# A change to a kernel

A Trainium2 kernel in raw Bass. Each change is traced through the code before it is run; then its result is given, and at the end why.

## The inputs

From the reference program:

~~~python
kernel_name = 'mk_seq_postln_d2_jaxref_r8_a2d4ea'
~~~

The reference program's inputs, by name, type and shape:

~~~text
L0_attn_x: float32 [8, 256, 256]
L0_attn_W_in: float32 [1024, 256]
L0_attn_conv_w: float32 [512, 1, 4]
L0_attn_conv_b: float32 [512]
L0_attn_W_out: float32 [256, 512]
L0_attn_W_mlp1: float32 [1024, 256]
L0_attn_W_mlp2: float32 [256, 1024]
L0_ffn_gate_w: float32 [32, 256]
L0_ffn_Wg: float32 [32, 256, 96]
L0_ffn_Wu: float32 [32, 256, 96]
L0_ffn_Wd: float32 [32, 96, 256]
L0_ffn_cWg: float32 [16, 256, 128]
L0_ffn_cWu: float32 [16, 256, 128]
L0_ffn_cWd: float32 [16, 128, 256]
L1_attn_Wq: float32 [256, 2048]
L1_attn_bq: float32 [2048]
L1_attn_Wk: float32 [256, 512]
L1_attn_bk: float32 [512]
L1_attn_Wv: float32 [256, 512]
L1_attn_bv: float32 [512]
L1_attn_Wo: float32 [2048, 256]
L1_attn_bo: float32 [256]
L1_ffn_gate_weight: float32 [16, 256]
L1_ffn_gate_up_weights: float32 [16, 352, 256]
L1_ffn_down_weights: float32 [16, 256, 176]
L1_ffn_shared_gate_up: float32 [704, 256]
L1_ffn_shared_down: float32 [256, 352]
~~~

## The kernel

This version passes the check below. Parts that the changes do not touch are left out, as marked.

~~~python
from contextlib import ExitStack
import numpy as np
import concourse.bass as bass
from concourse import mybir
ALU = mybir.AluOpType
ACT = mybir.ActivationFunctionType
AX_X = mybir.AxisListType.X
F32 = mybir.dt.float32
F32R = mybir.dt.float32r
BF16 = mybir.dt.bfloat16
U32 = mybir.dt.uint32
U16 = mybir.dt.uint16
P = 128
D = 256
DC = D // P
N_TOK = 8 * 256
SEQ = 256
BLK = 512
N_BLK = N_TOK // BLK
BPH = 2
N_HALF = N_BLK // BPH
TT = BLK // P
D_IN = 512
CT = D_IN // P
TAPS = 4
D_MLP = 4 * D
MT = D_MLP // P
# ... lines 28 to 34 left out
NE = 32
SMALL = 0.05
HEADS, DH, KV = 16, 128, 4
GRP = HEADS // KV
# ... lines 39 to 42 left out
def build_program(nc, xT, w_mix, conv_wb, gw0, gw1, moe_w, sel, w_att, att_b, ident_d, outT):
    with ExitStack() as keep:
# ... lines 45 to 49 left out
        xh = sb("xh", [P, DC, N_TOK], F32R)
        xl = sb("xl", [P, DC, N_TOK], F32R)
        ident = sb("ident", [P, P])
        ident_r = sb("ident_r", [P, P], F32R)
# ... lines 54 to 68 left out
        HT = BPH * TT
# ... lines 70 to 83 left out
        W_ATT = DC * HEADS * DH + 2 * DC * KV * DH + HEADS * D
        NR = 3
# ... lines 86 to 94 left out
        atth = sb("atth", [P, W_ATT], F32R)
        attl = sb("attl", [P, W_ATT], F32R)
# ... lines 97 to 129 left out
        with ExitStack() as phase:
            stack.append(phase)
            xbh = sb("xbh", [P, DC, BLK], F32R)
            xbl = sb("xbl", [P, DC, BLK], F32R)
# ... lines 134 to 137 left out
            vh = sb("vh", [P, TT, KV * DH], F32R)
            vl = sb("vl", [P, TT, KV * DH], F32R)
# ... lines 140 to 147 left out
        ps = keep.enter_context(nc.psum_tensor("ps", [P, 8, BLK], F32))
        STAT = 7
        def f32(ap):
            return ap.bitcast(F32)
        def cols(b):
            return bass.ds(b * BLK, BLK)
# ... lines 154 to 164 left out
        n_in = sem("n_in")
        n_pow = sem("n_pow")
        n_bc = sem("n_bc")
        n_x = sem("n_x")
        r_hh = sem("r_hh")
        r_hl = sem("r_hl")
        l_r = sem("l_r")
        l_sum = sem("l_sum")
        l_mean = sem("l_mean")
        l_xc = sem("l_xc")
        l_xh = sem("l_xh")
        l_xl = sem("l_xl")
# ... lines 177 to 195 left out
        g_lg = sem("g_lg")
# ... lines 197 to 217 left out
        xb_in = sem("xb_in")
        q_mm = sem("q_mm")
        k_mm = sem("k_mm")
        v_mm = sem("v_mm")
        q_hi = sem("q_hi")
        q_lo = sem("q_lo")
        k_hi = sem("k_hi")
        k_lo = sem("k_lo")
        v_hi = sem("v_hi")
        v_lo = sem("v_lo")
# ... lines 228 to 235 left out
        t_lo = sem("t_lo")
        o_mm = sem("o_mm")
        o_hi = sem("o_hi")
        o_lo = sem("o_lo")
        y_mm = sem("y_mm")
        store = sem("store")
        R1, R2, LN = "first", "second", "layer"
# ... lines 243 to 246 left out
        rank = {norm: n for n, norm in enumerate(order)}
        r_rank = {norm: n for n, norm in enumerate(x for x in order if x[0] != LN)}
        LN_OFF = rank[(LN, N_BLK)] - N_BLK
        def ln_rank(k):
            return rank[(LN, k)] if isinstance(k, int) else k + LN_OFF
        def r_of(k):
            if not isinstance(k, int):
                return ln_r[0]
            return ln_r[{2 * N_BLK - 2: 1, 2 * N_BLK - 1: 0}.get(k, 0 if 2 * N_BLK <= k < 3 * N_BLK else k % 2)]
        ROUTE_AFTER = {0: ln_rank(N_BLK - 2) + 1, 1: ln_rank(N_BLK - 1) + 1, 2: ln_rank(3 * N_BLK - 3) + 1, 3: ln_rank(3 * N_BLK - 1) + 1}
# ... lines 257 to 262 stand in the diff
        o_in, o_out, o_m1 = 0, DC * 2 * D_IN, DC * 2 * D_IN + CT * D
        o_m2 = o_m1 + DC * D_MLP
        def pair(hi, lo, o, n=P):
            return hi[:, o:o + n], lo[:, o:o + n]
        def w_in_t(c, ot):
            return pair(mixh, mixl, o_in + c * 2 * D_IN + ot * P)
        def w_out_t(c, m):
            return pair(mixh, mixl, o_out + c * D + m * P)
        def w_m1_t(c, j):
            return pair(mixh, mixl, o_m1 + c * D_MLP + j * P)
        def w_m2_t(c, m):
            return pair(mixh, mixl, o_m2 + c * D + m * P)
        o_q, o_k = 0, DC * HEADS * DH
        o_v = o_k + DC * KV * DH
        o_o = o_v + DC * KV * DH
        def w_q_t(c, h):
# ... lines 279 to 286 stand in the diff
            n = 0
            for (ah_, al_), (bh_, bl_) in terms:
                for a, b in ((ah_, bh_), (ah_, bl_), (al_, bh_)):
                    mm = nc.tensor.matmul(out, a, b, start=first and n == 0, stop=last and n == 3 * len(terms) - 1,
                                          skip_group_check=True)
                    n += 1
            return mm
# ... lines 294 to 297 left out
        def _(sp):
            def mix_load(c):
                if c >= 2:
                    sp.wait_ge(mix_lo, c - 1)
                sp.dma_start(ln_r[c % 2][:].rearrange("p a b -> p (a b)"), w_mix[:, c * RAWW:(c + 1) * RAWW]).then_inc(mix_in[c % 2], 16)
            def x_load(dst, b, done):
                sp.dma_start(dst[:], xT[:, :, b * BLK:(b + 1) * BLK]).then_inc(done, 16)
# ... lines 305 to 307 left out
            sp.dma_start(ident[:], ident_d).then_inc(const_in, 16)
            sp.dma_start(convw[:], conv_wb).then_inc(const_in, 16)
            sp.dma_start(attb[:], att_b).then_inc(const_in, 16)
            sp.dma_start(gwr[:, 0], gw0).then_inc(const_in, 16)
            sp.dma_start(gwr[:, 1], gw1).then_inc(const_in, 16)
            mix_load(2)
            x_load(a_xr, 0, axr_in)
            sp.wait_ge(n_x, rank[(R1, 0)] + 1)
# ... lines 316 to 318 left out
            for b in range(1, N_BLK):
                if b + 1 < N_BLK:
                    sp.wait_ge(n_x, rank[(R1, b)] + 1)
                    x_load(a_x, b + 1, ax_in)
                sp.wait_ge(l_r, b)
                x_load(a_xr, b, axr_in)
            def att_load(c, r):
                if not isinstance(c, int):
                    sp.wait_ge(att_lo, c - 1)
                sp.dma_start(raw[r][:], w_att[:, bass.ds(c * RAWW, RAWW)]).then_inc(att_in[r], 16)
            def tile_loads(g, t, s, first=False):
                if not first:
                    sp.wait_ge(w_lo, g - 1)
                sp.dma_start(wraw[s][:], moe_w[t]).then_inc(w_in[s], 16)
                if not first:
                    sp.wait_ge(e_c, BPH * (g - 1))
                sp.dma_start(selt[s][:].bitcast(U16), sel[t]).then_inc(sel_in[s], 16)
            sp.wait_ge(m2_mm, N_BLK * MT)
            sp.wait_ge(m1_lo, N_BLK * MT)
            sp.wait_ge(l_r, N_BLK)
            for half in range(N_HALF):
                for s in range(2):
                    tile_loads(half * TILES_0 + s, s, s, first=half == 0)
# ... lines 342 to 344 left out
                def pairs(first, end, chunks):
                    with sp.Fori(first, end) as i:
                        for s in range(2):
                            tile_loads(half * TILES_0 + 2 * i + s, sp.snap(2 * i + s), s)
# ... lines 349 to 351 left out
                if half == 0:
                    pairs(1, N_RAW_C // 2, True)
                    pairs(N_RAW_C // 2, TILES_0 // 2, False)
                else:
                    pairs(1, TILES_0 // 2, False)
# ... lines 357 to 363 stand in the diff
            sp.wait_ge(y_mm, N_BLK * HEADS)
            for half in range(N_HALF):
                g0 = first_tile(True, half)
                for s in range(2):
                    tile_loads(g0 + s, TILES_0 + s, (g0 + s) % 2, first=half == 0)
                with sp.Fori(1, TILES_1 // 2) as i:
                    for s in range(2):
                        tile_loads(g0 + 2 * i + s, sp.snap(TILES_0 + 2 * i + s), (g0 + s) % 2)
                tile_loads(g0 + TILES_1 - 1, TILES_0 + TILES_1 - 1, (g0 + TILES_1 - 1) % 2)
            for b in range(N_BLK):
                sp.wait_ge(n_x, ln_rank(3 * N_BLK + b) + 1)
                sp.dma_start(outT[:, :, b * BLK:(b + 1) * BLK], r_of(3 * N_BLK + b)[:]).then_inc(store, 16)
            sp.wait_ge(store, 16 * N_BLK)
        @block.gpsimd
        def _(pool):
# ... lines 379 to 381 left out
            def norm_pow(n):
                pool.wait_ge(n_in, n + 1)
                nc.gpsimd.tensor_tensor(n_powb[:], n_inb[:], half_c[:].broadcast_to([P, TT]), ALU.pow).then_inc(n_pow, 1)
            def norm(n):
                norm_sum(n)
                norm_pow(n)
            def ln_sum(k):
                pool.wait_ge(l_r, k + 1)
                pool.wait_ge(n_stat, ln_rank(k))
                nc.gpsimd.tensor_tensor(n_sumb[:], r_of(k)[:, 0], r_of(k)[:, 1], ALU.add).then_inc(l_sum, 1)
            def ln(k):
                ln_sum(k)
                norm(ln_rank(k))
            def y_low(b, ct):
# ... lines 396 to 398 left out
                nc.gpsimd.tensor_tensor(yl[:, ct], yt[:], f32(yh[:, ct]), ALU.subtract).then_inc(y_lo, 1)
            pool.wait_ge(const_ready, 7)
            norm(rank[(R1, 0)])
            norm(rank[(R1, 1)])
# ... lines 403 to 418 left out
            def tile_split(g, s, first=False):
# ... lines 420 to 424 left out
                nc.gpsimd.tensor_tensor(wl[s][:], wraw[s][:], f32(wh[s][:]), ALU.subtract).then_inc(w_lo, 1)
            def att_split(c, r):
                pool.wait_ge(att_in[r], 8 * (c - r) + 16)
                at = bass.ds(c * RAWW, RAWW)
                pool_round(atth[:, at], raw[r][:]).then_inc(att_hi, 1)
                pool.wait_ge(att_hi, c + 1)
                nc.gpsimd.tensor_tensor(attl[:, at], raw[r][:], f32(atth[:, at]), ALU.subtract).then_inc(att_lo, 1)
# ... lines 432 to 470 left out
        def _(act):
            def mix_split_hi(c):
                act.wait_ge(mix_in[c % 2], 16 * (c // 2 + 1))
                nc.scalar.copy(mixh[:, c * RAWW:(c + 1) * RAWW], ln_r[c % 2][:].rearrange("p a b -> p (a b)")).then_inc(mix_hi, 1)
# ... lines 475 to 478 left out
            def rms_hi(i, b):
                act.wait_ge(n_x, rank[(i, b)] + 1)
# ... lines 481 to 485 left out
                nc.scalar.copy(hh[w][:], n_sqb[:]).then_inc(r_hh, 1)
# ... lines 487 to 495 left out
            def ln_sq(k):
                act.wait_ge(l_xc, k + 1)
                norm_sq(ln_rank(k), r_of(k))
            def ln_hi(k, b):
                act.wait_ge(n_x, ln_rank(k) + 1)
                nc.scalar.copy(xh[:, :, cols(b)], r_of(k)[:]).then_inc(l_xh, 1)
            def xp_out(b, ct):
                act.wait_ge(xp_mm, b * CT + ct + 1)
                nc.scalar.copy(xp[ct % 2][:, :, TAPS - 1:], ps[:, 4 + ct % 2].rearrange("p (a t) -> p a t", a=2)).then_inc(xp_ev, 1)
# ... lines 505 to 510 left out
            def y_high(b, ct):
# ... lines 512 to 514 left out
                nc.scalar.copy(yh[:, ct], yt[:]).then_inc(y_hi, 1)
# ... lines 516 to 520 left out
            def routing_act(u):
                act.wait_ge(g_dif, u + 1)
                nc.scalar.activation(ex[:], ex[:], ACT.Exp).then_inc(g_exp, 1)
                if u < N_HALF:
                    nc.scalar.activation(sc[:], lg[:], ACT.Exp, scale=-1.0).then_inc(g_exp, 1)
# ... lines 526 to 529 left out
            nc.scalar.copy(gwh[:], gwr[:]).then_inc(const_ready, 1)
            nc.scalar.copy(ident_r[:], ident[:]).then_inc(const_ready, 1)
            nc.scalar.copy(ident_b[:], ident[:]).then_inc(const_ready, 1)
            rms_hi(R1, 0)
            for b in range(-1, N_BLK):
# ... lines 535 to 573 left out
                else:
                    for j in range(MT):
# ... lines 576 to 584 left out
                        if b == N_BLK - 1 and j == 1:
                            routing_act(0)
# ... lines 587 to 589 left out
            def step_hi(n, q):
                act.wait_ge(e_t2, n + 1)
                nc.scalar.copy(ah[q][:], t2[q][:]).then_inc(e_ah, 1)
# ... lines 593 to 598 left out
            def sums_out(k0, done):
                act.wait_ge(e_dn, done)
                for q in range(BPH):
                    nc.scalar.copy(r_of(k0 + q)[:], ps[:, 2 * q:2 * q + 2]).then_inc(l_r, 1)
            def experts(phase_d, half):
                g0 = first_tile(phase_d, half)
                due = due_norms(phase_d, half)
                def between(i):
                    k = due[i // 4]
                    if i % 4 == 1:
                        ln_sq(k)
                    if i % 4 == 3 and k < 3 * N_BLK:
                        ln_hi(k, k % N_BLK)
# ... lines 612 to 617 left out
                for s in range(2):
                    tile_act(g0 + 2 * last_pair + s,
                             (lambda i: routing_act(2 * phase_d + 1) if i == 1 else None) if half == 0 else None, 2 * s)
# ... lines 621 to 623 left out
                    with act.Fori(TILES_L // 2, TILES_0 // 2) as i:
                        for s in range(2):
                            tile_act(g0 + 2 * i + s)
                if phase_d and half:
                    act.wait_ge(store, 16 * BPH)
                k0 = (3 if phase_d else 1) * N_BLK + half * BPH
# ... lines 630 to 637 stand in the diff
            def head_exp(b, h):
                act.wait_ge(s_neg, b * HEADS + h + 1)
                for t in range(TT):
                    nc.scalar.activation(pr[h % 2][:, t], ps[:, 2 + t // 2, (t % 2) * SEQ:(t % 2 + 1) * SEQ], ACT.Exp,
                                         bias=smx[h % 2][:, t:t + 1], scale=SCALE,
                                         accum_out=ssum[h % 2][:, t:t + 1]).then_inc(s_exp, 1)
            def head_t(b, h):
                act.wait_ge(t_mm, b * HEADS + h + 1)
                nc.scalar.copy(pth[:], ps[:, 4:6].rearrange("p a (k q) -> p a k q", k=2)).then_inc(t_hi, 1)
            def head_o(b, h):
                act.wait_ge(o_mm, b * HEADS + h + 1)
                nc.scalar.activation(oh[:], ps[:, 7], ACT.Identity, bias=attb[:, HEADS + KV + h // GRP:HEADS + KV + h // GRP + 1]).then_inc(o_hi, 1)
# ... lines 650 to 675 stand in the diff
                ln_sq(k)
        @block.vector
        def _(dve):
            nc.vector.memset(mean_w[:], 1.0 / D).then_inc(const_ready, 1)
            nc.vector.memset(half_c[:], -0.5).then_inc(const_ready, 1)
# ... lines 681 to 686 left out
            def mix_split_lo(c):
                dve.wait_ge(mix_hi, c + 1)
                o = c * RAWW
                nc.vector.tensor_tensor(mixl[:, o:o + RAWW], ln_r[c % 2][:].rearrange("p a b -> p (a b)"),
                                        f32(mixh[:, o:o + RAWW]), ALU.subtract).then_inc(mix_lo, 1)
            def norm_floor(n, layer):
                dve.wait_ge(n_stat, n + 1)
                if layer:
                    nc.vector.tensor_scalar(n_inb[:], ps[:, STAT, 0:TT], EPS, None, ALU.add).then_inc(n_in, 1)
                else:
                    nc.vector.tensor_scalar(n_inb[:], ps[:, STAT, 0:TT], TINY, None, ALU.max).then_inc(n_in, 1)
            def stat_bc():
                return ps[:, STAT:STAT + 1].broadcast_to([P, DC, BLK])
            def rms_mul(i, b):
                dve.wait_ge(n_bc, rank[(i, b)] + 1)
                x = a_x if i == R1 else a_x1
                nc.vector.tensor_tensor(n_sqb[:], x[:], stat_bc(), ALU.mult).then_inc(n_x, 1)
            def rms_lo(i, b):
                dve.wait_ge(r_hh, r_rank[(i, b)] + 1)
                w = 0 if i == R1 else 1
                nc.vector.tensor_tensor(hl[w][:], n_sqb[:], f32(hh[w][:]), ALU.subtract).then_inc(r_hl, 1)
            def ln_center(k):
                dve.wait_ge(l_mean, k + 1)
                nc.vector.tensor_tensor(r_of(k)[:], r_of(k)[:], stat_bc(), ALU.subtract).then_inc(l_xc, 1)
            def ln_mul(k):
                dve.wait_ge(n_bc, ln_rank(k) + 1)
                nc.vector.tensor_tensor(r_of(k)[:], r_of(k)[:], stat_bc(), ALU.mult).then_inc(n_x, 1)
            def ln_lo(k, b):
                dve.wait_ge(l_xh, k + 1)
                nc.vector.tensor_tensor(xl[:, :, cols(b)], r_of(k)[:], f32(xh[:, :, cols(b)]), ALU.subtract).then_inc(l_xl, 1)
# ... lines 717 to 732 left out
            def relu_lo(b, j):
                dve.wait_ge(m1_hi, b * MT + j + 1)
                nc.vector.scalar_tensor_tensor(out=rl[:, j % NR], in0=ps[:, 4 + j % 3], scalar=0.0, in1=f32(rh[:, j % NR]),
                                               op0=ALU.max, op1=ALU.subtract).then_inc(m1_lo, 1)
            def advance(table, n=1000):
                for _ in range(n):
                    if next(table, None) is None:
                        return
# ... lines 741 to 743 left out
            def routing_dve(u):
# ... lines 745 to 752 left out
                nc.vector.tensor_copy(lg[:, :, 0:ne], ps[:, STAT, 0:HT * ne].rearrange("p (t e) -> p t e", t=HT)).then_inc(g_lg, 1)
# ... lines 754 to 757 left out
                dve.wait_ge(g_lg, u + 1)
# ... lines 759 to 761 left out
                nc.vector.tensor_tensor(ex[:], lg[:], bc(lmx[:]), ALU.subtract).then_inc(g_dif, 1)
# ... lines 763 to 850 left out
            nc.vector.tensor_tensor(gwl[:], gwr[:], f32(gwh[:]), ALU.subtract).then_inc(gwl_ready, 1)
# ... lines 852 to 854 left out
            for b in range(-1, N_BLK):
                nxt = b + 1 < N_BLK
                if b >= 1:
                    dve.wait_ge(m2_mm, b * MT)
                    dve.wait_ge(x01_done, b)
                    nc.vector.tensor_tensor(r_of(b - 1)[:], ps[:, 2:4], a_xr[:], ALU.add).then_inc(l_r, 1)
# ... lines 861 to 871 left out
                if b == N_BLK - 1:
                    table = routing_dve(0)
# ... lines 874 to 903 left out
                else:
                    for j in range(MT):
# ... lines 906 to 915 left out
                        if b == N_BLK - 1:
                            advance(table, 2 if j < 2 else 7)
            dve.wait_ge(m2_mm, N_BLK * MT)
            dve.wait_ge(x01_done, N_BLK)
            nc.vector.tensor_tensor(r_of(N_BLK - 1)[:], ps[:, 2:4], a_xr[:], ALU.add).then_inc(l_r, 1)
            advance(table)
            routing_table(0)
            def tile_dve(g, between=None, i0=0):
                for q in range(BPH):
# ... lines 925 to 932 left out
                    nc.vector.tensor_tensor(al[q][:], t2[q][:], f32(ah[q][:]), ALU.subtract).then_inc(e_al, 1)
                    if between:
                        between(i0 + q)
            def experts(phase_d, half):
                g0 = first_tile(phase_d, half)
                due = due_norms(phase_d, half)
                def between(i):
                    k = due[i // 4]
                    if i % 4 == 0:
                        ln_center(k)
                    if i % 4 == 1:
                        norm_floor(ln_rank(k), True)
                    if i % 4 == 2:
                        ln_mul(k)
                    if i % 4 == 3 and k < 3 * N_BLK:
                        ln_lo(k, k % N_BLK)
# ... lines 949 to 954 left out
                table = routing_dve(2 * phase_d + 1) if half == 0 else None
                for s in range(2):
                    tile_dve(g0 + 2 * last_pair + s, (lambda i: advance(table, 12 if i else 3)) if table else None, 2 * s)
                if table:
                    advance(table)
                    routing_table(2 * phase_d + 1)
                if phase_d:
                    tile_dve(g0 + TILES_1 - 1)
                else:
                    with dve.Fori(TILES_L // 2, TILES_0 // 2) as i:
                        for s in range(2):
# ... lines 966 to 976 stand in the diff
                                               op0=ALU.add, op1=ALU.subtract).then_inc(q_lo, 1)
            def head_max(b, h):
                dve.wait_ge(s_mm, b * HEADS + h + 1)
                nc.vector.reduce_max(smx[h % 2][:], ps[:, 2:4].rearrange("p a (k q) -> p (a k) q", k=2), AX_X).then_inc(s_max, 1)
                dve.wait_ge(s_max, b * HEADS + h + 1)
                nc.vector.tensor_scalar(smx[h % 2][:], smx[h % 2][:], -SCALE, None, ALU.mult).then_inc(s_neg, 1)
            def head_norm(b, h):
                dve.wait_ge(s_exp, (b * HEADS + h + 1) * TT)
                nc.vector.reciprocal(ssum[h % 2][:], ssum[h % 2][:]).then_inc(s_inv, 1)
                dve.wait_ge(s_inv, b * HEADS + h + 1)
                nc.vector.tensor_tensor(pr[h % 2][:], pr[h % 2][:], ssum[h % 2][:, :, None].broadcast_to([P, TT, SEQ]), ALU.mult).then_inc(s_prob, 1)
            def head_t(b, h):
                dve.wait_ge(t_hi, b * HEADS + h + 1)
                nc.vector.tensor_tensor(ptl[:].rearrange("p a k q -> p a (k q)"), ps[:, 4:6], f32(pth[:]).rearrange("p a k q -> p a (k q)"), ALU.subtract).then_inc(t_lo, 1)
            def head_o(b, h):
                dve.wait_ge(o_hi, b * HEADS + h + 1)
                nc.vector.scalar_tensor_tensor(out=ol[:], in0=ps[:, 7], scalar=attb[:, HEADS + KV + h // GRP:HEADS + KV + h // GRP + 1], in1=f32(oh[:]),
                                               op0=ALU.add, op1=ALU.subtract).then_inc(o_lo, 1)
            def kv_k(b, k):
# ... lines 996 to 1028 stand in the diff
                ln_center(k)
                norm_floor(ln_rank(k), True)
                ln_mul(k)
        @block.tensor
        def _(pe):
            def norm_stat(n):
                pe.wait_ge(n_sum, n + 1)
                if not isinstance(n, int) or n:
                    pe.wait_ge(n_x, n)
                for t in range(TT):
                    mm = nc.tensor.matmul(ps[:, STAT, t:t + 1], n_sumb[:, t * P:(t + 1) * P], mean_w[:, 0:1], start=True, stop=True,
                                          skip_group_check=True)
                mm.then_inc(n_stat, 1)
            def norm_bc(n):
                pe.wait_ge(n_pow, n + 1)
                for t in range(TT):
                    mm = nc.tensor.matmul(ps[:, STAT, t * P:(t + 1) * P], n_powb[:, t:t + 1].broadcast_to([P, P]), ident[:],
                                          start=True, stop=True, skip_group_check=True)
                mm.then_inc(n_bc, 1)
            def ln_mean(k):
                pe.wait_ge(l_sum, k + 1)
                pe.wait_ge(n_x, ln_rank(k))
                nc.tensor.matmul(ps[:, STAT], mean_w[:], n_sumb[:], start=True, stop=True).then_inc(l_mean, 1)
            def project(b, ct, kind):
# ... lines 1053 to 1060 left out
                product(ps[:, bank], [(w_in_t(c, kind * CT + ct), (hh[0][:, c], hl[0][:, c])) for c in range(DC)])\
                    .then_inc(z_mm if kind else xp_mm, 1)
            def mix_product(b, ct):
# ... lines 1064 to 1066 left out
                for m in range(DC):
                    mm = product(ps[:, m], [(w_out_t(ct, m), (yh[:, ct], yl[:, ct]))], first=ct == 0, last=ct == CT - 1)
                if ct == CT - 1:
                    mm.then_inc(mix_out, 1)
            def mlp_up(b, j):
# ... lines 1072 to 1078 left out
                product(ps[:, 4 + j % 3], [(w_m1_t(c, j), (hh[1][:, c], hl[1][:, c])) for c in range(DC)]).then_inc(m1_mm, 1)
            def mlp_down(b, j):
                pe.wait_ge(m1_lo, b * MT + j + 1)
                if b and j == 0:
                    pe.wait_ge(l_r, b)
                for m in range(DC):
                    mm = product(ps[:, 2 + m], [(w_m2_t(j, m), (rh[:, j % NR], rl[:, j % NR]))], first=j == 0, last=j == MT - 1)
                mm.then_inc(m2_mm, 1)
            def routing_logits(u):
                layer, half = divmod(u, N_HALF)
                ne = E0 if layer == 0 else E1
                last = {0: N_BLK - 2, 1: N_BLK, 2: 3 * N_BLK - 2, 3: 3 * N_BLK}[u]
                pe.wait_ge(gwl_ready, 1)
                pe.wait_ge(l_xl, last)
                pe.wait_ge(n_x, ROUTE_AFTER[u])
                for t in range(HT):
                    tok = slice(half * HT * P + t * P, half * HT * P + (t + 1) * P)
                    mm = product(ps[:, STAT, t * ne:(t + 1) * ne],
                                 [((xh[:, c, tok], xl[:, c, tok]), (gwh[:, layer, c, 0:ne], gwl[:, layer, c, 0:ne])) for c in range(DC)])
                mm.then_inc(g_mm, 1)
# ... lines 1099 to 1103 left out
            for b in range(-1, N_BLK):
# ... lines 1105 to 1133 left out
                if b == N_BLK - 1:
                    pe.wait_ge(g_lg, 1)
# ... lines 1136 to 1154 left out
            def routing_transposes(u, i):
# ... lines 1156 to 1158 left out
                for t in range(HT):
                    mm = nc.tensor.transpose(ps[0:3 * NE, STAT].bitcast(BF16)[:, t * P:(t + 1) * P],
                                             cpart[i][:, t].rearrange("p a e -> p (a e)"), ident_b[:])
                mm.then_inc(g_tr, 1)
            def seed(half, q):
                tok = slice((half * BPH + q) * BLK, (half * BPH + q + 1) * BLK)
# ... lines 1165 to 1167 left out
            def down(n, s, q):
                pe.wait_ge(e_al, n + 1)
                for m in range(DC):
                    o = 2 * D + m * P
                    mm = product(ps[:, 2 * q + m], [(pair(wh[s], wl[s], o), (ah[q][:], al[q][:]))], first=False, last=True)
                mm.then_inc(e_dn, 1)
            def tile_pe(g, s, half, table, first=False, before=None, after=None, i0=0):
                pe.wait_ge(w_lo, g + 1)
                for q in range(BPH):
                    n = BPH * g + q
                    tok = slice((half * BPH + q) * BLK, (half * BPH + q + 1) * BLK)
                    if before:
                        before(i0 + q)
                    for bank, o, freed, done in ((4, 0, e_sg, e_g), (5, D, e_t1, e_u)):
                        if not isinstance(n, int) or n >= 1:
                            pe.wait_ge(freed, n)
                        product(ps[:, bank], [(pair(wh[s], wl[s], o + c * P), (xh[:, c, tok], xl[:, c, tok])) for c in range(DC)])\
                            .then_inc(done, 1)
                    if after:
                        after(i0 + q)
                    if not (first and q == 0):
                        down(n - 1, s if q else 1 - s, 1 - q)
                    if not isinstance(n, int) or n >= 1:
# ... lines 1191 to 1193 left out
                    nc.tensor.matmul(ps[:, 6], selt[s][:], cwt[table][:, half, q * BLK:(q + 1) * BLK], start=True, stop=True).then_inc(e_c, 1)
            def experts(phase_d, half):
# ... lines 1196 to 1198 left out
                def before(i):
                    if i % 4 == 2:
                        norm_bc(ln_rank(due[i // 4]))
                def after(i):
                    if i % 4 == 0:
                        ln_mean(due[i // 4])
                    if i % 4 == 1:
                        norm_stat(ln_rank(due[i // 4]))
                    if i == 1:
                        pe.wait_ge(l_r, k0)
                        for q in range(BPH):
                            seed(half, q)
                pe.wait_ge(g_cwt, {(0, 0): 2, (0, 1): 4, (1, 0): 5, (1, 1): 6}[(phase_d, half)])
                for s in range(2 * len(due)):
                    tile_pe(g0 + s, (g0 + s) % 2, half, 0, first=s == 0, before=before, after=after, i0=2 * s)
# ... lines 1214 to 1217 left out
                def route(i):
                    if i == 0:
                        routing_logits(2 * phase_d + 1)
                for s in range(2):
                    tile_pe(g0 + 2 * last_pair + s, (g0 + s) % 2, half, 0, before=route if half == 0 else None, i0=2 * s)
# ... lines 1223 to 1230 left out
                        for s in range(2):
                            tile_pe(g0 + 2 * i + s, s, half, 1)
                    down(BPH * (g0 + TILES_0) - 1, 1, 1)
            for t in range(2):
                routing_transposes(0, t)
# ... lines 1236 to 1253 stand in the diff
                    sq = slice((t // 2) * SEQ, (t // 2 + 1) * SEQ)
                    mm = product(ps[:, 2 + t // 2, (t % 2) * SEQ:(t % 2 + 1) * SEQ],
                                 [((qh[h % 2][:, t * P:(t + 1) * P], ql[h % 2][:, t * P:(t + 1) * P]), (kh[k][:, sq], kl[k][:, sq]))])
# ... lines 1257 to 1263 stand in the diff
                        for qt in range(2):
                            mm = nc.tensor.transpose(ps[:, 4 + a, kt * SEQ + qt * P:kt * SEQ + (qt + 1) * P],
                                                     pr[h % 2][:, 2 * a + qt, kt * P:(kt + 1) * P], ident[:])
# ... lines 1267 to 1274 stand in the diff
                                 [((vh[:, 2 * a + kt, kc], vl[:, 2 * a + kt, kc]), (pth[:, a, kt], ptl[:, a, kt])) for kt in range(2)])
                mm.then_inc(o_mm, 1)
            def head_y(b, h):
# ... lines 1278 to 1323 stand in the diff
            for k in range(4 * N_BLK - BPH, 4 * N_BLK):
                ln_mean(k)
                norm_stat(ln_rank(k))
# ... lines 1327 to 1359 stand in the diff
def _tiles(gate, up, down, n_tiles):
    hidden = gate.shape[0]
    out = np.zeros((n_tiles, P, 3, D), gate.dtype)
    for w, which in ((gate, 0), (up, 1), (down, 2)):
        full = np.zeros((n_tiles * P, D), w.dtype)
# ... lines 1365 to 1430 left out
~~~

## The check

Each version is built for the chip and then run in the instruction-level simulator with its race detector on. The run must end, and the outputs must be finite and agree with the reference within bounds. A version can fail by a data race, a semaphore race, a deadlock, NaN or inf, wrong values, a read of memory that it has not written, or a refusal by the build. The simulator fills memory that was never written with NaN and refuses most reads of bytes that still belong to an earlier tile.

## Change 1, to the kernel above

~~~diff
--- before.py
+++ after.py
@@ -257,6 +257,16 @@
         def due_norms(phase_d, half):
             k0 = (3 if phase_d else 1) * N_BLK
             return [k0, k0 + 1] if half else [k0 - 1]
+        def att_norms(b):
+            if isinstance(b, int) and b == 0:
+                k = 2 * N_BLK - 2
+                return {3: k, 8: k + 1}, {4: k, 11: k + 1}, {7: k, 12: k + 1}
+            k = b + 2 * N_BLK - 1
+            return {3: k}, {4: k}, {7: k}
+        def att_norm_block(b, h):
+            if isinstance(b, int) and b == 0:
+                return N_BLK - 2 if h < 10 else N_BLK - 1
+            return b - 1
         RAWW = 1024
         N_RAW_A = W_MIX // RAWW
         N_RAW_C = W_ATT // RAWW
@@ -279,8 +289,8 @@
             return pair(atth, attl, o_q + c * HEADS * DH + h * DH)
         def w_k_t(c, k):
             return pair(atth, attl, o_k + c * KV * DH + k * DH)
-        def w_v_t(c):
-            return pair(atth, attl, o_v + c * KV * DH, KV * DH)
+        def w_v_t(c, g):
+            return pair(atth, attl, o_v + c * KV * DH + g * DH)
         def w_o_t(h, m):
             return pair(atth, attl, o_o + h * D + m * P)
         def product(out, terms, first=True, last=True):
@@ -357,7 +367,7 @@
             sp.wait_ge(e_dn, BPH * N_HALF * TILES_0)
             for b in range(N_BLK):
                 if b:
-                    sp.wait_ge(q_mm, b * HEADS)
+                    sp.wait_ge(v_mm, b * KV)
                 sp.wait_ge(l_xl, N_BLK + b + 1)
                 sp.dma_start(f32(xbh[:]), f32(xh[:, :, b * BLK:(b + 1) * BLK])).then_inc(xb_in, 16)
                 sp.dma_start(f32(xbl[:]), f32(xl[:, :, b * BLK:(b + 1) * BLK])).then_inc(xb_in, 16)
@@ -630,8 +640,6 @@
                 sums_out(k0, BPH * (g0 + (TILES_1 if phase_d else TILES_0)))
             for half in range(N_HALF):
                 experts(False, half)
-            ln_sq(2 * N_BLK - 2)
-            ln_hi(2 * N_BLK - 2, N_BLK - 2)
             def head_q(b, h):
                 act.wait_ge(q_mm, b * HEADS + h + 1)
                 nc.scalar.activation(qh[h % 2][:], ps[:, 6], ACT.Identity, bias=attb[:, h:h + 1]).then_inc(q_hi, 1)
@@ -650,26 +658,28 @@
             def kv_k(b, k):
                 act.wait_ge(k_mm, b * KV + k + 1)
                 nc.scalar.activation(kh[k % 2][:], ps[:, 6], ACT.Identity, bias=attb[:, HEADS + k:HEADS + k + 1]).then_inc(k_hi, 1)
-            def attention(b, last):
-                for t in range(TT):
-                    act.wait_ge(v_mm, b * TT + t + 1)
-                    nc.scalar.copy(vh[:, t], ps[:, 2 + t]).then_inc(v_hi, 1)
-                def side(h):
-                    if h == -3:
-                        ln_sq(b + 2 * N_BLK - 1)
-                    if h == 0:
-                        ln_hi(b + 2 * N_BLK - 1, (N_BLK - 1 if isinstance(b, int) and b == 0 else b - 1))
-                    if last and h == 4:
-                        routing_act(2)
-                att_schedule(b, k=kv_k, q=head_q, exp=head_exp, t=head_t, o=head_o, side=side)
+            def value(b, g, h):
+                act.wait_ge(v_mm, b * KV + g + 1)
+                nc.scalar.copy(vh[:, :, g * DH:(g + 1) * DH], ps[:, 6].rearrange("p (t d) -> p t d", t=TT)).then_inc(v_hi, 1)
+            def att_sums(b):
                 act.wait_ge(y_mm, b * HEADS + HEADS)
                 for m in range(DC):
                     ins = nc.scalar.activation(ln_r[0][:, m], ps[:, m], ACT.Identity, bias=attb[:, HEADS + 2 * KV + m:HEADS + 2 * KV + m + 1])
                 ins.then_inc(l_r, 1)
-            attention(0, False)
+            def attention(b, first=False, last=False):
+                mean, _, factor = att_norms(b)
+                def side(h):
+                    if h in mean:
+                        ln_sq(mean[h])
+                    if h in factor:
+                        ln_hi(factor[h], att_norm_block(b, h))
+                    if last and h == 4:
+                        routing_act(2)
+                att_schedule(b, first, last, k=kv_k, v=value, q=head_q, exp=head_exp, sums=att_sums, t=head_t, o=head_o, end=side)
+            attention(0, first=True)
             with act.Fori(1, N_BLK - 1) as b:
-                attention(b, False)
-            attention(N_BLK - 1, True)
+                attention(b)
+            attention(N_BLK - 1, last=True)
             for half in range(N_HALF):
                 experts(True, half)
             for k in range(4 * N_BLK - BPH, 4 * N_BLK):
@@ -966,11 +976,6 @@
                             tile_dve(g0 + 2 * i + s)
             for half in range(N_HALF):
                 experts(False, half)
-            k = 2 * N_BLK - 2
-            ln_center(k)
-            norm_floor(ln_rank(k), True)
-            ln_mul(k)
-            ln_lo(k, k % N_BLK)
             def head_q(b, h):
                 dve.wait_ge(q_hi, b * HEADS + h + 1)
                 nc.vector.scalar_tensor_tensor(out=ql[h % 2][:], in0=ps[:, 6], scalar=attb[:, h:h + 1], in1=f32(qh[h % 2][:]),
@@ -996,33 +1001,35 @@
                 dve.wait_ge(k_hi, b * KV + k + 1)
                 nc.vector.scalar_tensor_tensor(out=kl[k % 2][:], in0=ps[:, 6], scalar=attb[:, HEADS + k:HEADS + k + 1], in1=f32(kh[k % 2][:]),
                                                op0=ALU.add, op1=ALU.subtract).then_inc(k_lo, 1)
-            def attention(b, last):
-                k = b + 2 * N_BLK - 1
+            def value(b, g, h):
+                dve.wait_ge(v_hi, b * KV + g + 1)
+                kc = slice(g * DH, (g + 1) * DH)
+                nc.vector.tensor_tensor(vl[:, :, kc], ps[:, 6].rearrange("p (t d) -> p t d", t=TT), f32(vh[:, :, kc]), ALU.subtract).then_inc(v_lo, 1)
+            def attention(b, first=False, last=False):
+                mean, var, factor = att_norms(b)
                 table = routing_dve(2) if last else None
-                if last:
-                    advance(table, 1)
-                for t in range(TT):
-                    dve.wait_ge(v_hi, b * TT + t + 1)
-                    nc.vector.tensor_tensor(vl[:, t], ps[:, 2 + t], f32(vh[:, t]), ALU.subtract).then_inc(v_lo, 1)
-                    if t == 1:
-                        ln_center(k)
                 def side(h):
-                    if h == -3:
-                        norm_floor(ln_rank(k), True)
-                    if h == -2:
-                        ln_mul(k)
-                    if h == 0:
-                        ln_lo(k, (N_BLK - 1 if isinstance(b, int) and b == 0 else b - 1))
-                    if last and 3 <= h < HEADS:
+                    if h - 1 in factor:
+                        ln_lo(factor[h - 1], att_norm_block(b, h - 1))
+                    if h in mean:
+                        ln_center(mean[h])
+                    if h in var:
+                        norm_floor(ln_rank(var[h]), True)
+                    if h in factor:
+                        ln_mul(factor[h])
+                    if last and h == 0:
+                        advance(table, 1)
+                def end(h):
+                    if last and h >= 3:
                         advance(table, 2 if h < 5 else 4)
-                att_schedule(b, k=kv_k, q=head_q, mx=head_max, norm=head_norm, t=head_t, o=head_o, side=side)
+                att_schedule(b, first, last, k=kv_k, v=value, q=head_q, mx=head_max, norm=head_norm, before=side, t=head_t, o=head_o, end=end)
                 if last:
                     advance(table)
                     routing_table(2)
-            attention(0, False)
+            attention(0, first=True)
             with dve.Fori(1, N_BLK - 1) as b:
-                attention(b, False)
-            attention(N_BLK - 1, True)
+                attention(b)
+            attention(N_BLK - 1, last=True)
             for half in range(N_HALF):
                 experts(True, half)
             for k in range(4 * N_BLK - BPH, 4 * N_BLK):
@@ -1236,18 +1243,23 @@
             for half in range(N_HALF):
                 experts(0, half)
             def kv_k(b, k):
-                if k:
+                if k or not isinstance(b, int) or b:
                     pe.wait_ge(q_lo, b * HEADS + k * GRP)
-                product(ps[:, 6], [(w_k_t(c, k), (xbh[:, c], xbl[:, c])) for c in range(DC)]).then_inc(k_mm, 1)
-            def head_q(b, h):
-                if h % GRP == 0:
-                    pe.wait_ge(k_lo, b * KV + h // GRP + 1)
-                else:
-                    pe.wait_ge(q_lo, b * HEADS + h)
-                product(ps[:, 6], [(w_q_t(c, h), (xbh[:, c], xbl[:, c])) for c in range(DC)]).then_inc(q_mm, 1)
+                product(ps[:, 6], [(w_k_t(c, k), (xh[:, c, cols(b)], xl[:, c, cols(b)])) for c in range(DC)]).then_inc(k_mm, 1)
+            def value(b, g, bank_free):
+                bank_free()
+                if g == 0:
+                    pe.wait_ge(xb_in, b * 32 + 32)
+                for t in range(TT):
+                    tok = slice(t * P, (t + 1) * P)
+                    mm = product(ps[:, 6, t * DH:(t + 1) * DH], [((xbh[:, c, tok], xbl[:, c, tok]), w_v_t(c, g)) for c in range(DC)])
+                mm.then_inc(v_mm, 1)
+            def head_q(b, h, bank_free):
+                bank_free()
+                product(ps[:, 6], [(w_q_t(c, h), (xh[:, c, cols(b)], xl[:, c, cols(b)])) for c in range(DC)]).then_inc(q_mm, 1)
             def head_s(b, h):
                 pe.wait_ge(q_lo, b * HEADS + h + 1)
-                if h:
+                if h or not isinstance(b, int) or b:
                     pe.wait_ge(s_exp, (b * HEADS + h) * TT)
                 k = (h // GRP) % 2
                 for t in range(TT):
@@ -1257,7 +1269,7 @@
                 mm.then_inc(s_mm, 1)
             def head_t(b, h):
                 pe.wait_ge(s_prob, b * HEADS + h + 1)
-                if h:
+                if h or not isinstance(b, int) or b:
                     pe.wait_ge(t_lo, b * HEADS + h)
                 for a in range(2):
                     for kt in range(2):
@@ -1267,8 +1279,10 @@
                 mm.then_inc(t_mm, 1)
             def head_o(b, h):
                 pe.wait_ge(t_lo, b * HEADS + h + 1)
-                if h:
+                if h or not isinstance(b, int) or b:
                     pe.wait_ge(o_lo, b * HEADS + h)
+                if h % GRP == 0:
+                    pe.wait_ge(v_lo, b * KV + h // GRP + 1)
                 kc = slice((h // GRP) * DH, (h // GRP + 1) * DH)
                 for a in range(2):
                     mm = product(ps[:, 7, a * SEQ:(a + 1) * SEQ],
@@ -1278,46 +1292,60 @@
                 if h == 0:
                     pe.wait_ge(l_r, b + 2 * N_BLK)
                     for m in range(DC):
-                        nc.tensor.matmul(ps[:, m], ident_r[:], xbh[:, m], start=True, stop=False, skip_group_check=True)
-                        nc.tensor.matmul(ps[:, m], ident_r[:], xbl[:, m], start=False, stop=False, skip_group_check=True)
+                        nc.tensor.matmul(ps[:, m], ident_r[:], xh[:, m, cols(b)], start=True, stop=False, skip_group_check=True)
+                        nc.tensor.matmul(ps[:, m], ident_r[:], xl[:, m, cols(b)], start=False, stop=False, skip_group_check=True)
                 pe.wait_ge(o_lo, b * HEADS + h + 1)
                 for m in range(DC):
                     mm = product(ps[:, m], [(w_o_t(h, m), (oh[:], ol[:]))], first=False, last=h == HEADS - 1)
                 mm.then_inc(y_mm, 1)
-            def attention(b, last):
-                k = b + 2 * N_BLK - 1
-                if last:
-                    routing_logits(2)
-                pe.wait_ge(xb_in, b * 32 + 32)
-                if not isinstance(b, int) or b:
-                    pe.wait_ge(t_lo, b * HEADS)
-                else:
-                    pe.wait_ge(l_r, 2 * N_BLK)
-                for t in range(TT):
-                    if t == 2:
-                        if last:
-                            pe.wait_ge(g_lg, 3)
-                        ln_mean(k)
-                    tok = slice(t * P, (t + 1) * P)
-                    product(ps[:, 2 + t], [((xbh[:, c, tok], xbl[:, c, tok]), w_v_t(c)) for c in range(DC)]).then_inc(v_mm, 1)
+            def attention(b, first=False, last=False):
+                mean, var, factor = att_norms(b)
                 def side(h):
-                    if h == -3:
-                        norm_stat(ln_rank(k))
-                        pe.wait_ge(v_lo, b * TT + TT)
-                    if h == -2:
-                        norm_bc(ln_rank(k))
-                    if h == -1:
-                        pe.wait_ge(n_x, ln_rank(k) + 1)
-                att_schedule(b, k=kv_k, q=head_q, s=head_s, t=head_t, o=head_o, y=head_y, side=side)
+                    if h in mean or h in var or h in factor or (last and h == 0):
+                        pe.wait_ge(o_lo, b * HEADS + h)
+                    if h in mean:
+                        ln_mean(mean[h])
+                    if h in var:
+                        norm_stat(ln_rank(var[h]))
+                    if h in factor:
+                        norm_bc(ln_rank(factor[h]))
+                    if last and h == 0:
+                        routing_logits(2)
+                def sums(b, h):
+                    if h in mean:
+                        pe.wait_ge(l_xc, mean[h] + 1)
+                    if h in var:
+                        pe.wait_ge(n_in, ln_rank(var[h]) + 1)
+                    if h in factor:
+                        pe.wait_ge(n_x, ln_rank(factor[h]) + 1)
+                    if last and h == 0:
+                        pe.wait_ge(g_lg, 3)
+                    head_o(b, h)
+                def after(done, n):
+                    return lambda: pe.wait_ge(done, n)
+                def query(bq, h):
+                    if h % GRP == 0:
+                        free = after(k_lo, bq * KV + h // GRP + 1)
+                    elif h % GRP == 2 and not (first and bq is b and h == 2) and not (last and h >= 10):
+                        free = after(v_lo, bq * KV + {2: 3, 6: 4, 10: 5, 14: 6}[h])
+                    else:
+                        free = after(q_lo, bq * HEADS + h)
+                    head_q(bq, h, free)
+                def values(bv, g, h):
+                    if h >= 0:
+                        free = after(q_lo, b * HEADS + h + 4)
+                    else:
+                        free = after(v_lo, g) if g else after(q_lo, 3)
+                    value(bv, g, free)
+                att_schedule(b, first, last, k=kv_k, v=values, q=query,
+                             s=head_s, t=head_t, after=side, o=sums, y=head_y)
             pe.wait_ge(att_lo, N_RAW_C)
-            k = 2 * N_BLK - 2
-            ln_mean(k)
-            norm_stat(ln_rank(k))
-            norm_bc(ln_rank(k))
-            attention(0, False)
+            pe.wait_ge(l_xl, N_BLK + 1)
+            pe.wait_ge(l_r, 2 * N_BLK)
+            attention(0, first=True)
             with pe.Fori(1, N_BLK - 1) as b:
-                attention(b, False)
-            attention(N_BLK - 1, True)
+                attention(b)
+            attention(N_BLK - 1, last=True)
             routing_transposes(2, 0)
             for half in range(N_HALF):
                 experts(1, half)
@@ -1327,33 +1355,71 @@
                 norm_bc(ln_rank(k))
 def tr_count(u, i):
     return 2 * u + i if u < N_HALF else 2 * N_HALF + (u - N_HALF)
-def att_schedule(b, k=None, q=None, s=None, mx=None, exp=None, norm=None, t=None, o=None, y=None, side=None):
-    for h in range(-3, HEADS + 1):
-        if t and 0 <= h < HEADS:
+def att_schedule(b, first, last, k=None, v=None, q=None, s=None, mx=None, exp=None, norm=None, sums=None,
+                 before=None, t=None, after=None, o=None, y=None, end=None):
+    def at(h):
+        return (b, h) if h < HEADS else (b + 1, h - HEADS)
+    def do(step, h):
+        if step and (h < HEADS or not last):
+            step(*at(h))
+    def y_step(h):
+        if y and h:
+            y(b, h - 1)
+        elif y and not first:
+            y(b - 1, HEADS - 1)
+    def k_step(h):
+        if k and (h < HEADS or not last):
+            bk, hk = at(h)
+            k(bk, hk // GRP)
+    if first:
+        for h in range(-3, 0):
+            if h == -3:
+                k_step(0)
+            do(q, h + 3)
+            if h == -1:
+                do(exp, 0)
+                do(norm, 0)
+            if h >= -2:
+                do(s, h + 2)
+                do(mx, h + 2)
+        for g in range(KV - 1):
+            if v:
+                v(b, g, -1)
+    for h in range(HEADS):
+        if before:
+            before(h)
+        if t:
             t(b, h)
-        new_k = h + 3 < HEADS and (h + 3) % GRP == 0
-        if new_k and k:
-            k(b, (h + 3) // GRP)
-        if new_k and y and 1 <= h <= HEADS:
-            y(b, h - 1)
-        if q and h + 3 < HEADS:
-            q(b, h + 3)
-        if not new_k and y and 1 <= h <= HEADS:
-            y(b, h - 1)
-        if 0 <= h + 1 < HEADS:
-            if exp:
-                exp(b, h + 1)
-            if norm:
-                norm(b, h + 1)
-        if o and 0 <= h < HEADS:
+        if after:
+            after(h)
+        new_k = (h + 3) % GRP == 0
+        if new_k:
+            k_step(h + 3)
+        else:
+            do(q, h + 3)
+        y_step(h)
+        do(exp, h + 1)
+        do(norm, h + 1)
+        if sums and h == 0 and not first:
+            sums(b - 1)
+        if o:
             o(b, h)
-        if 0 <= h + 2 < HEADS:
-            if s:
-                s(b, h + 2)
-            if mx:
-                mx(b, h + 2)
-        if side:
-            side(h)
+        if new_k:
+            do(q, h + 3)
+        do(s, h + 2)
+        do(mx, h + 2)
+        if v and h % GRP == 2:
+            if h == 2:
+                v(b, KV - 1, h)
+            elif not last:
+                v(b + 1, h // GRP - 1, h)
+        if end:
+            end(h)
+    if last:
+        if y:
+            y(b, HEADS - 1)
+        if sums:
+            sums(b)
 def _rows(w, k):
     n = w.shape[1]
     return w.reshape(k, P, n).transpose(1, 0, 2).reshape(P, k * n)
~~~

### Trace

1. Hunks in order.
- `att_norms`, `att_norm_block`: tables placing the layer norms (k = 6 and 7 for b = 0, else b + 7) inside the head loop.
- `w_v_t(c, g)`: V weights per group of 128 columns.
- SP: reload of `xbh`/`xbl` gated by `v_mm >= b*KV`.
- ACT: the norm of k = 6 before attention is removed. `value` copies bank 6 to `vh[:, :, group]`, `att_sums` is split out, and `side` runs at `end`.
- DVE: the same norm is removed. `value` writes `vl` from bank 6, and `side` runs as `before`.
- PE: K, Q and the residual read `xh`/`xl` at `cols(b)`. V goes to bank 6. Waits for bank 6 arrive as `bank_free`. Norm matmuls into bank 7 sit between `t` and `o`.
- `att_schedule`: prologue only when `first`, with steps of block b+1 issued at the end of block b.

2. SP and `xbh`. Block b's V groups are issued as g = 0, 1, 2 in the previous block (or the prologue) and g = 3 at h = 2 of b. Load 1 waits `v_mm >= 4`, the last read of block 0. `value(1,0)` at h = 6 of block 0 waits `xb_in >= 64`, and SP needs `l_xl >= 6` for that, which k = 5 gave in the experts. Load 2 needs `l_xl >= 7` (k = 6, `ln_lo` at h = 8 of block 0) and `v_mm >= 8` (h = 2 of block 1). `value(2,0)` waits 96 at h = 6 of block 1. No cycle.

3. Direct reads of `xh`. Block 0 is covered by `pe.wait_ge(l_xl, N_BLK + 1)`, that is 5. K(1,0) reads block 1 at h = 13 of block 0, after `value(1,0)` waited for the DMA that itself followed `l_xl >= 6`. Block 2 is reached in the same way. Is a block overwritten too early? `ln_hi(8)` writes block 0 in attention 1. Its chain starts at `att_sums(0)`, which waits `y_mm >= 16`, after every block 0 read on PE. Closed by that wait.

4. `vh`/`vl` reuse. `value(1,0)` comes after `o(0,6)` in PE order, and group 0 is last read by `o(0,3)`. ACT writes only after `v_mm`. Groups 1 and 2 refill at h = 10 and 14, after heads 7 and 11. Group 3 refills at h = 2 of the next block, after head 15. `head_o` waits `v_lo >= b*4 + h//4 + 1`: at h = 12 of block 0 it needs 4, supplied by the value at h = 2. Good.

5. Bank 7. At h = 3 PE waits `o_lo >= b*16+3`, runs `ln_mean`, and `sums` waits `l_xc` before `head_o`. DVE stands at `ln_center` before its `head_t(3)`. PE's `t(3)` needs `s_prob` of head 3, produced in iteration 2, and `t_lo` of head 2. No cycle. h = 4 and 7 have the same shape, waiting `n_in` and `n_x`. In block 0, k = 7 uses h = 8, 11, 12, and `ln_lo(6)` precedes `ln_center(7)` at h = 8. The Pool's attention part is left out; the visible `ln_sum` and `norm_pow` waits allow this order.

6. `ln_r[0]` is rewritten by `att_sums(0)`, while k = 7 also lives there. `ln_lo(7)` at h = 13 precedes `head_o(0,15)` on DVE. Its `o_lo` gates `y(0,15)`, which gates `y_mm >= 16`. Ordered. Banks 0 and 1 are seeded by `y(b,0)` at h = 1 after `l_r >= b+8`, while the sums sit at h = 0. Ordered too.

7. Bank 6, walked in issue order for block 0. Prologue: k0, q0, q1, q2, then v0, v1, v2. Iterations: h=0 q3; h=1 k1, q4; h=2 q5, v3; h=3 q6; h=4 q7; h=5 k2, q8; h=6 q9, v(1,0); h=7 q10; and so on to h=13 k(1,0), q(1,0); h=14 q(1,1), v(1,2); h=15 q(1,2).
 - q0 waits `k_lo >= 1`, q1 `q_lo >= 1`, q2 by its exception `q_lo >= 2`. v0 waits `q_lo >= 3`, v1 `v_lo >= 1`, v2 `v_lo >= 2`. All match the previous user.
 - k1 waits `q_lo >= 4`, q4 `k_lo >= 2`, v3 `q_lo >= 6`, q6 `v_lo >= 4`, q10 `v_lo >= 5`, q14 `v_lo >= 6`, q(1,2) `v_lo >= 7`. All match.
 - q3 in a middle block follows q(b,2), and `q_lo >= b*16+3` is right there.
 - q3 in block 0 follows v2, whose readers finish at `v_lo >= 3`. Its h % 4 is 3, so the branch is `free = after(q_lo, bq * HEADS + h)`, that is `q_lo >= 3`. That value was already required before v0.

8. Does another wait stand between v2 and q3 on PE? After v2 comes `head_t(0,0)`: `pe.wait_ge(s_prob, 1)`, with the `t_lo` wait skipped for h = 0 and b = 0. DVE produces that `s_prob` in `norm(0)` of the prologue, before its three `value` calls. `side(0)` waits for nothing: 0 is in none of the tables and `last` is false. `y_step(0)` comes after q3 and does nothing when `first`. So neither `v_lo >= 3` nor `v_hi >= 3` is implied.

9. Consequence: ACT's `nc.scalar.copy(vh[:, :, g * DH...], ps[:, 6]...)` for g = 2 and the DVE subtract that reads `ps[:, 6]` are unordered with the q3 product, which starts with `start=True` in bank 6. The Trainium skill's PSUM page asks for a semaphore guard per bank and quadrant between a TensorE write and readers. PE's program order does not order PE's write here against the ACT and DVE reads. The eight transposes of `head_t(0,0)` give delay, not order, so values might survive, but the accesses remain unordered.

10. Remaining places. Bank 6 entering attention: `l_r >= 8` follows the last `e_dn`, which follows `e_al`, after the last expert use. Q and K double buffers: q(h+3) reuses the slot of head h+1, whose `s` was issued an iteration earlier. `head_s(1,0)` waits `s_exp >= 64`, supplied by `exp(0,15)` in the same iteration. In the last block `routing_logits(2)` waits `l_xl >= 10` and n_x through k = 9, both done in attention 2. It waits `o_lo` before and `g_lg` after. The operands have legal shapes: the V output is 128 columns per token tile, four in one bank.

11. Weighing: no deadlock, uninitialised read or illegal operand appears. The one fault is the q(0,3) write to bank 6 against the reads of V group 2, missing on every schedule because no semaphore covers it. The forecast is a data race reported in the first attention block.

Verdict before the run: it fails with a data race (chance of passing: 8 in 100).

### Result

The version failed with a data race.

~~~text
PsumBankConflict: PSUM bank conflict (core 0): Activation READ(ps) and the earlier PE WRITE(ps) both use PSUM bank 6, partitions 0-31, and nothing orders them: the earlier instruction is PE instruction #4108 and engine Activation is only synchronized with PE instructions through #4094.
Prior Instruction I-6860 :  PE Matmult out=[dt.float32@ps_set+3072:[[4096, 128], [1, 512]]] in=[dt.float32r@xh_set+2048:[[4096, 128], [1, 512]], dt.float32r@attl_set+2432:[[10240, 128], [1, 128]]] start_tensor_calc=False stop_tensor_calc=True tile_size=(128, 128) tile_position=(0, 0)  update:S[q_mm]++1
Current Instruction I-1444 : ACT TensorCopy wait:S[v_mm]>=3 out=[dt.float32r@vh_set+256:[[2048, 128], [512, 4], [1, 128]]] in=[dt.float32@ps_set+3072:[[4096, 128], [1, 512]]]  update:S[v_hi]++1
~~~

## Trying a fix

Steps 7 to 9: PE #4108, waiting to bump `q_mm`, is q(0,3) overwriting bank 6; the Activation copy with `v_mm`>=3 into `vh_set+256` reads V group 2 there. The repair must make q(0,3) wait for `v_lo` 3, which follows both readers.

~~~diff
--- before.py
+++ after.py
@@ -1327,4 +1327,6 @@
                     if h % GRP == 0:
                         free = after(k_lo, bq * KV + h // GRP + 1)
+                    elif first and bq is b and h == 3:
+                        free = after(v_lo, KV - 1)
                     elif h % GRP == 2 and not (first and bq is b and h == 2) and not (last and h >= 10):
                         free = after(v_lo, bq * KV + {2: 3, 6: 4, 10: 5, 14: 6}[h])
~~~

DVE raises `v_lo` to 3 only after `v_hi` 3, so both reads of group 2 precede q(0,3). DVE and ACT issue those steps in the prologue, before anything that needs q(0,3), so no cycle arises. A recount of every other bank 6 handover in first, middle and last blocks finds matching waits. The remaining risk is a second fault hidden by this one, such as in the left-out Pool lines or the later norms in bank 7. Chance of passing: 85 in 100.

The patched version passed the check.

The run confirms the added `v_lo` wait and meets no second fault, though the patched version was not run on a chip. The patch cures the fault: both readers of V group 2 finish before q(0,3) writes. It takes back no part of the change. The recounted bank 6 handovers show no other place to mend.

## Why change 1 failed

The deciding rule is the checker's, stated in the message: accesses by two engines to one PSUM bank, in the same group of 32 partitions, must be ordered. The Trainium skill's PSUM page asks for the same semaphore guard. Before the change V used banks 2 to 5, so head 3 followed head 2 in bank 6 and the wait on `q_lo` was enough. On a chip nothing orders the pair either: by that page an overlap raises `PSUM_COLLISION` and corrupts reads, and a late reader would take query data as V.

The trace in hindsight. The forecast of a data race in the first attention block was right. Steps 7, 8 and 9 decide the case, and they hold on a recount: the stale wait, the absence of another one, and the two unguarded readers. Step 5 rested partly on the left-out Pool attention lines, and step 10's entry into bank 6 on left-out expert lines. The patched version, which adds only this wait, passed, so neither place held a fault that the check finds.

To carry over. When a new producer is inserted into a rotation over one PSUM bank, list the bank's users in issue order, prologue included, and check that before each user some wait, its own or one already passed, covers every reader of the preceding user. The first trip after a special prologue needs its own entry.
